# Conditioned low-rank GELU layer followed by a top-4 mixture-of-experts feed-forward network

A Trainium2 kernel in raw Bass, and a series of changes to it. Each change is traced through the code, then its result is given.

Sixteen batches of 512 tokens pass in 64 slots of 128 through a layer with a low-rank term and GELU, and a router picks four of sixteen experts for each token. Pool scatters every GELU row by indirect DMA into per-expert rings in the DRAM tensor `xg` and records tiles of rows in `table`. The sync engine loads those tiles `LAG - 2` steps behind the slots. TensorE runs the two expert matmuls on values split into high and low parts, the Scalar and Vector engines empty PSUM, and Pool scatters the results into `yt` for a final sum. Each engine runs its own instruction stream, and only counting semaphores order them, with 16 added for each DMA.

## The inputs

The reference program's inputs, by name, type and shape:

~~~text
x: float32 [16, 512, 512]
fside_Bx1x1024x16_0: float32 [16, 1, 512, 16]
cond_1024: float32 [16, 512]
L0_cond_W: float32 [512, 512]
L0_cond_fc_bias: float32 [512]
L0_ffn_w_router: float32 [512, 16]
L0_ffn_b_router: float32 [16]
L0_ffn_w1: float32 [2048, 512]
L0_ffn_b1: float32 [2048]
L0_ffn_w2: float32 [512, 2048]
L0_ffn_b2: float32 [512]
~~~

## The kernel

This version passes the check below. Parts that the changes do not touch are left out, as marked.

~~~python
from contextlib import ExitStack
import concourse.bass as bass
from concourse import mybir
P = 128
NB = 16
NTOK = 512
D = 512
NE = 16
KC = D // P
TOPK = 4
ROWS = NB * NTOK
TILE = 512
FULL = (ROWS * TOPK - NE * (TILE - 1) + TILE - 1) // TILE
HALF = TILE // 2
HALVES = (ROWS * TOPK - FULL * TILE + NE * (HALF - 1)) // HALF
NTILE = FULL + (HALVES + 1) // 2
SLOTS = 4 * NB
LAG = 28
RING = 12
LRING = RING * TILE
LREG = LRING + TILE // 2
W = D + 16
RANK = 16
SUM = 256
NSUM = ROWS // SUM
ZP = 6 * RANK
ZB = ZP + 2
WARM = 48
PRE = 46
LATE = 36
MORE = 39, 43, 55
EARLY = 12
AHEAD = EARLY + 8
ALU = mybir.AluOpType
ACT = mybir.ActivationFunctionType
AX = mybir.AxisListType
F32 = mybir.dt.float32
F32R = mybir.dt.float32r
BF16 = mybir.dt.bfloat16
I32 = mybir.dt.int32
LOWRANK_SCALE = 1.0 / (512 * 16)
HI, LO = 0, 1
def unlocked_by(j):
    return (j + 19) // 4 - 1 if j < FULL else NB
def chunks(j):
    return 2 if j == NTILE - 1 and HALVES % 2 == 1 else 4
def experts(j):
    return 1 if j < FULL else chunks(j) // 2
def x_buffer(s):
    return s if s < 4 else s % 2
def x_in(s):
    return 16 if s < 4 else 16 * ((s - 4) // 2 + 2)
def row_buffer(b):
    return b % 3 if b < 6 else b % 2
def rows_sent(b):
    return 64 * sum(row_buffer(i) == row_buffer(b) for i in range(b + 1))
def rows_before(b):
    return max((i for i in range(b) if row_buffer(i) == row_buffer(b)), default=None)
def result_buffers():
    used, at = [], {}
    for j in range(NTILE):
        n = 2 if j < LATE else 3 if j < MORE[0] or j >= MORE[2] else 4 if j < MORE[1] else 5
        used.append(min(range(n), key=lambda k: (at.get(k, -1), k)))
        at[used[-1]] = j
    return used
RESULT_BUFFER = result_buffers()
def result_buffer(j):
    return RESULT_BUFFER[j]
def results_sent(j):
    return 16 * sum(chunks(i) for i in range(j + 1) if result_buffer(i) == result_buffer(j))
def results_before(j):
    return max((i for i in range(j) if result_buffer(i) == result_buffer(j)), default=None)
def turn_counts():
    batch, tile, n, taken = {}, {}, 0, []
    for s in range(LAG + NTILE):
        if 1 <= s <= SLOTS:
            batch[s - 1] = n
            taken.append(None)
            n += 1
        if 0 <= s - LAG + 1 < NTILE:
            for c in range(chunks(s - LAG + 1)):
                tile[s - LAG + 1, c] = n
                taken.append(len(tile))
                n += 1
    return batch, tile, taken
TURN_BATCH, TURN_TILE, TAKEN = turn_counts()
def rows_in(j):
    return sum(16 * (experts(i) + 1) for i in range(j % 2, j + 1, 2))
def per_half(j):
    return sum(experts(i) for i in range(j + 1))
def adaln_ffn(nc, xT, xrow, fvT, fuT, cond, fc, wT, wrT, br, w1T, b1T, w2T, b2R, outT):
    with ExitStack() as ctx:
        def sb(name, shape, dt):
            return ctx.enter_context(nc.sbuf_tensor(name, shape, dt))
        def sem(name):
            return ctx.enter_context(nc.semaphore(name))
        xg = nc.dram_tensor("xg", (LREG * NE, W), F32, kind="Internal").ap()
        yt = nc.dram_tensor("yt", (ROWS * TOPK, D), F32, kind="Internal").ap()
        table = nc.dram_tensor("table", (P, 8), I32, kind="Internal").ap()
        gbd = nc.dram_tensor("gbd", (NB, D), F32, kind="Internal").ap()
        w1f = sb("w1f", [P, NE, D], F32)
# ... lines 102 to 118 left out
        ones = sb("ones", [P, P], BF16)
        base = sb("base", [P, NE], BF16)
        tokid = sb("tokid", [P, SLOTS], I32)
        b1c = sb("b1c", [P, NE], F32)
        brc = sb("brc", [P, 1], F32)
# ... lines 124 to 129 left out
        lrec = sb("lrec", [P, 4], F32)
        prob = sb("prob", [P, 4, NE + 4], F32)
        top = sb("top", [P, 4, 8], F32)
        rep = sb("rep", [P, 4, NE + 4], F32)
        keep = sb("keep", [P, 4, NE], BF16)
        msum = sb("msum", [P, NE], F32)
        macc = sb("macc", [P, NE], BF16)
        lim = sb("lim", [P, NE], F32)
        ix = sb("ix", [P, 3, 4, TOPK], I32)
        thr = sb("thr", [NE, NE], F32)
        cmp = sb("cmp", [NE, NE], F32)
        small = sb("small", [NE, 12], F32)
        tpair = sb("tpair", [NE, 2], BF16)
        tpos = sb("tpos", [NE, 1], I32)
        tval = sb("tval", [NE, 2, 4], I32)
        thalf = sb("thalf", [NE, 2], I32)
        hoff = sb("hoff", [NE, 2], F32)
        tzero = sb("tzero", [P, 2, 4], I32)
        tabi = sb("tabi", [P, 2, 2, 4], I32)
        order = sb("order", [P, 2], I32)
        above = sb("above", [P, 4, TOPK - 1], F32)
        kth = sb("kth", [P, 4], F32)
        idd = sb("idd", [P, 4], F32)
        skip = sb("skip", [P, 4], F32)
        warm = sb("warm", [P, 1], F32)
        ids = sb("ids", [P, 8, 4], I32)
        pace = sb("pace", [P, 16], F32)
        lay = [ctx.enter_context(nc.psum_tensor(f"lay{c}", [P, 512], F32)) for c in range(2)]
        trn = [ctx.enter_context(nc.psum_tensor(f"trn{c}", [P, 512], F32)) for c in range(2)]
        hid = ctx.enter_context(nc.psum_tensor("hid", [P, 512], F32))
        rps = ctx.enter_context(nc.psum_tensor("rps", [P, 512], F32))
        yps = [ctx.enter_context(nc.psum_tensor(f"yps{c}", [P, 512], F32)) for c in range(2)]
        over, slot, stop8 = lexp, lsub, top
        fcr = ys[0:NE, 0, 0, :]
        gb = ys[0:NE, 0, 1, :]
        wst = gr[:, 0, :, 0:D]
        spare, ebase, cnt, fold, fnew, isnew, tover, tdif, twice, tsec, tnum, tskip = (
            small[:, n:n + 1] for n in range(12))
        lgT = fu[:, :]
        gs = stx[:, 2:4, :].rearrange("p n d -> p (n d)").rearrange("p (k t) -> p k t", k=KC)
        wls = w2l[:, 0:8, :].rearrange("p (k h) d -> p k h d", h=2)
        uw = w2l[0:ZB, 12, :]
        zs = w2l[0:ZB, 13, :]
        vw = w2l[:, 14, 0:KC * 6 * RANK].rearrange("p (k a h r) -> p k a h r", k=KC, a=3, h=2)
        w2h = xs[:, :, :, :, :].rearrange("p n k h t -> p (n k h) t")
        w1x = (w1c, w2c)
        grows = [grow[:, n, :, :] for n in range(2)]
        grows.append(ys[:, :, :, :].rearrange("p n c d -> p (n c d)")[:, 8 * D - 4 * W:].rearrange("p (q w) -> p q w", w=W))
        growis = [g.bitcast(I32) for g in grows]
        yss = (ys[:, 0, :, :], ys[:, 1, :, :], stx, grow[:, 0, :, 0:D], grow[:, 1, :, 0:D])
        b2f = fu
# ... lines 181 to 183 left out
        xin = ([w2f[:, 2 * m:2 * m + 2, :] for m in range(8)]
               + [grow[:, n, 2 * m:2 * m + 2, 0:D] for n in range(2) for m in range(2)]
               + [gr[:, n, 2 * m:2 * m + 2, 0:D] for n in range(2) for m in range(2)]
               + [w1f[:, 2 * m:2 * m + 2, :] for m in range(8)])
        gri = gr[:, :, :, :].bitcast(I32)
        s_w = [sem(f"s_w_{k}") for k in range(KC)]
        s_x = [sem(f"s_x_{n}") for n in range(4)]
        s_fv, s_fu, s_c, s_br, s_gb, s_ws, s_t0, s_tb, s_pad, s_b2 = (
            sem(n) for n in ("s_fv", "s_fu", "s_c", "s_br", "s_gb", "s_ws", "s_t0", "s_tb", "s_pad", "s_b2"))
        s_sc = [[sem(f"s_sc_{n}_{q}") for q in range(4)] for n in range(3)]
        s_y = [sem(f"s_y_{n}") for n in range(5)]
        s_yin = [sem(f"s_yin_{n}") for n in range(len(yin))]
        s_xr = [sem(f"s_xr_{n}") for n in range(len(xin))]
        s_out = [sem(f"s_out_{n}") for n in range(4)]
        s_last = [sem(f"s_last_{n}") for n in range(2)]
        s_gr = [sem(f"s_gr_{n}") for n in range(2)]
        g_z, g_id, g_up, g_tok, g_k, g_s, g_pace = (
            sem(n) for n in ("g_z", "g_id", "g_up", "g_tok", "g_k", "g_s", "g_pace"))
        p_z, p_w, p_r, p_lt, p_rk, p_cnt, p_pos, p_tn, p_f1, p_y = (
            sem(n) for n in ("p_z", "p_w", "p_r", "p_lt", "p_rk", "p_cnt", "p_pos", "p_tn", "p_f1", "p_y"))
        a_wh, a_xh, a_v, a_u, a_z, a_gel, a_exp, a_tn, a_hv, a_hh, a_w1, a_w2, a_p2, a_one, a_y = (
            sem(n) for n in ("a_wh", "a_xh", "a_v", "a_u", "a_z", "a_gel", "a_exp", "a_tn", "a_hv", "a_hh",
                             "a_w1", "a_w2", "a_p2", "a_one", "a_y"))
        v_c, v_gb, v_wl, v_xl, v_v, v_u, v_z, v_tn, v_id, v_lg, v_k, v_sub, v_keep, v_ms = (
            sem(n) for n in ("v_c", "v_gb", "v_wl", "v_xl", "v_v", "v_u", "v_z", "v_tn", "v_id", "v_lg",
                             "v_k", "v_sub", "v_keep", "v_ms"))
        v_sv, v_macc, v_ix, v_ta, v_tb, v_hl, v_w1, v_w2, v_p2, v_y, v_one, v_cnt, v_sum = (
            sem(n) for n in ("v_sv", "v_macc", "v_ix", "v_ta", "v_tb", "v_hl", "v_w1", "v_w2", "v_p2", "v_y", "v_one", "v_cnt", "v_sum"))
        block = ctx.enter_context(nc.Block())
        @block.sync
        def _(sp):
            def load_x(s):
                if s >= 4:
                    sp.wait_ge(v_xl, s - 3 if s < 6 else s - 1)
                sp.dma_start(stx[:, x_buffer(s), :], xT[s]).then_inc(s_x[x_buffer(s)], 16)
            def load_v(b):
                if b > 0:
                    sp.wait_ge(v_v, b)
                sp.dma_start(fv[:, :, :], fvT[b]).then_inc(s_fv, 16)
            def load_u(b):
                if b > 0:
                    sp.wait_ge(v_u, b)
                if b > 1:
                    sp.wait_ge(p_lt, b - 1)
                sp.dma_start(fu[0:ZP, :], fuT[b]).then_inc(s_fu, 16)
                sp.dma_start(fu[ZP:ZB, :], gbd[b:b + 1, :].broadcast_to([2, D])).then_inc(s_fu, 16)
# ... lines 230 to 241 left out
            for dst, src in ((brc[0:NE, :], br), (wrz[:, :, 0:NE], wrT), (b1c[:, :], b1T)):
                sp.dma_start(dst, src).then_inc(s_br, 16)
            sp.wait_ge(g_z, 5)
            sp.dma_start(table, tzero[:, :, :].rearrange("p h f -> p (h f)")).then_inc(s_t0, 16)
            r = [sp.alloc_register(f"r_sp{n}") for n in range(4)]
            def load_tile(j):
                b = unlocked_by(j)
                if j >= FULL:
                    sp.wait_ge(s_tb, 16 * (NB + 2))
                    b = NB - 1
                else:
                    sp.wait_ge(s_tb, 16 * (b + 1))
                n, size = (experts(j), HALF) if j >= FULL else (1, TILE)
                at = []
                for h in range(n):
                    sp.reg_load(r[2 * (j % 2) + h], table[j:j + 1, 4 * h + 1:4 * h + 2])
                    at.append(sp.snap(r[2 * (j % 2) + h], min_val=0, max_val=LREG * NE - size))
                for i in range(b + 1):
                    if i + 3 > b or i == 5:
                        for q in range(4):
                            sp.wait_ge(s_sc[row_buffer(i)][q], rows_sent(i))
                if j >= FULL:
                    sp.wait_ge(s_pad, 16 * NE)
                if j < 2:
                    sp.wait_ge(v_wl, KC)
                else:
                    sp.wait_ge(p_tn, TURN_TILE[j - 2, 3] + 1)
                    sp.wait_ge(v_id, j - 1)
                    sp.wait_ge(v_w1, per_half(j - 2))
                for h in range(n):
                    sp.dma_start(gr[:, j % 2, size // P * h:size // P * (h + 1), :], xg[bass.DynSlice(at[h], size), :].rearrange(
                        "(p c) d -> p c d", p=P)).then_inc(s_gr[j % 2], 16)
                sp.dma_start(tabi[:, j % 2, :, :].rearrange("p h f -> p (h f)"),
                             table[j:j + 1, :].broadcast_to([P, 8])).then_inc(s_gr[j % 2], 16)
            def load_sum(i):
                n = len(xin)
                if i >= n:
                    sp.wait_ge(v_sum, 2 * (i - n) + 2)
                sp.dma_start(xin[i % n], xrow[i * SUM:(i + 1) * SUM, :].rearrange(
                    "(p h) d -> p h d", p=P)).then_inc(s_xr[i % n], 16)
            def load_parts(i):
                sp.dma_start(yin[i % len(yin)], yt[i * SUM * TOPK:(i + 1) * SUM * TOPK, :].rearrange(
                    "(p r) d -> p r d", p=P)).then_inc(s_yin[i % len(yin)], 16)
            for s in range(LAG + NTILE):
                b, q = divmod(s, 4)
                j = s - LAG
                if s + 6 < SLOTS:
                    load_x(s + 6)
                if q == 2 and b + 1 < NB:
                    load_u(b + 1)
                if q == 2 and b + 2 < NB:
                    load_v(b + 2)
                if 2 <= s < 2 + NE:
                    sp.dma_start(w1f[:, s - 2, :], w1T[s - 2]).then_inc(s_ws, 16)
                    sp.dma_start(w2f[:, s - 2, :], w2T[s - 2]).then_inc(s_ws, 16)
                if LAG <= s < LAG + 3 * NE and (s - LAG) % 3 == 0:
                    e = (s - LAG) // 3
                    sp.dma_start(xg[e * LREG:e * LREG + HALF, :],
                                 xrow.rearrange("r d -> (r d)")[0:HALF * W].rearrange("(r d) -> r d", d=W)
                                 ).then_inc(s_pad, 16)
                if 0 <= j + 2 < NTILE:
                    load_tile(j + 2)
                if s == SLOTS + 16:
                    sp.wait_ge(p_tn, TURN_BATCH[SLOTS - 1] + 1)
                    sp.wait_ge(v_ix, NB)
                    sp.wait_ge(v_p2, NE)
                    sp.wait_ge(v_w2, PRE)
                    sp.wait_ge(p_lt, NB)
                    sp.wait_ge(v_u, NB)
                    sp.dma_start(b2f[:, :], b2R).then_inc(s_b2, 16)
                if s == SLOTS + 16 + 8:
                    for n in (3, 4):
                        sp.wait_ge(s_y[n], results_sent(max(i for i in range(NTILE) if result_buffer(i) == n)))
                if SLOTS + 16 <= s < SLOTS + 16 + EARLY:
                    load_sum(s - SLOTS - 16)
            for n, j in enumerate((NTILE - 2, NTILE - 1)):
                sp.wait_ge(p_tn, TURN_TILE[j, chunks(j) - 1] + 1)
                sp.wait_ge(v_id, j + 1)
                for m in range(2):
                    load_sum(EARLY + 2 * n + m)
            sp.wait_ge(v_w1, per_half(NTILE - 1))
            for i in range(EARLY + 4, len(xin)):
                load_sum(i)
            sp.wait_ge(p_y, 4 * NTILE - 4 + chunks(NTILE - 1))
            for j in range(NTILE - 3, NTILE):
                sp.wait_ge(s_y[result_buffer(j)], results_sent(j))
            def load_last(h):
                sp.dma_start(yin[(NSUM - 1) % len(yin)][:, 4 * h:4 * h + 4, :],
                             yt[(NSUM - 1) * SUM * TOPK:NSUM * SUM * TOPK, :].rearrange(
                                 "(p r) d -> p r d", p=P)[:, 4 * h:4 * h + 4, :]).then_inc(s_last[h], 16)
            for i in range(len(yin)):
# ... lines 333 to 354 left out
        def _(pool):
            pool.memset(idf[:, :], 0.0).then_inc(g_z, 1)
            pool.memset(upper[:, :], 0.0).then_inc(g_z, 1)
            pool.memset(base[:, :], 0.0).then_inc(g_z, 1)
            pool.memset(tzero[:, :, 0:2], 0).then_inc(g_z, 1)
            pool.memset(tzero[:, :, 2:4], HALF).then_inc(g_z, 1)
            pool.wait_ge(g_z, 5)
            pool.affine_select(out=idf[:, :], in_=idf[:, :], compare_op=ALU.not_equal, fill=1.0, base=0,
                               pattern=[[-1, P]], channel_multiplier=1).then_inc(g_id, 1)
            pool.affine_select(out=upper[:, :], in_=upper[:, :], compare_op=ALU.is_ge, fill=1.0, base=0,
                               pattern=[[-1, P]], channel_multiplier=1).then_inc(g_up, 1)
            for p, each, first in ((0, LRING, 0), (32, HALF, HALF), (64, 0, 1)):
                pool.wait_ge(g_up, 1 + p // 32)
                pool.iota(base[p:p + 1, :], [[each, NE]], base=first, channel_multiplier=0,
                          allow_small_or_imprecise_dtypes=True).then_inc(g_up, 1)
            pool.wait_ge(g_up, 4)
            pool.iota(tokid[:, :], [[TOPK * P, SLOTS]], base=0, channel_multiplier=TOPK).then_inc(g_tok, 1)
            pool.iota(thr[:, :], [[TILE, NE]], base=TILE, channel_multiplier=0,
                      allow_small_or_imprecise_dtypes=True).then_inc(g_k, 1)
            pool.iota(spare[:, :], [[0, 1]], base=96, channel_multiplier=1,
                      allow_small_or_imprecise_dtypes=True).then_inc(g_k, 1)
            pool.iota(ebase[:, :], [[0, 1]], base=HALF, channel_multiplier=LREG,
                      allow_small_or_imprecise_dtypes=True).then_inc(g_k, 1)
            pool.iota(tval[:, :, 0], [[0, 2]], base=0, channel_multiplier=1).then_inc(g_k, 1)
            pool.memset(tval[:, :, 1:4], 0).then_inc(g_k, 1)
            pool.iota(twice[:, :], [[0, 1]], base=2 * 96, channel_multiplier=2,
                      allow_small_or_imprecise_dtypes=True).then_inc(g_k, 1)
            pool.iota(hoff[:, :], [[HALF, 2]], base=0, channel_multiplier=0,
                      allow_small_or_imprecise_dtypes=True).then_inc(g_k, 1)
            pool.iota(lim[:, :], [[LREG, NE]], base=LREG, channel_multiplier=0,
                      allow_small_or_imprecise_dtypes=True).then_inc(g_k, 1)
            pool.iota(order[:, :], [[1, 2]], base=0, channel_multiplier=2).then_inc(g_k, 1)
            pool.memset(sumk[:, :], 0.0).then_inc(g_s, 1)
            for k in range(KC):
                pool.wait_ge(g_s, k + 1)
                pool.affine_select(out=sumk[:, :], in_=sumk[:, :], compare_op=ALU.not_equal, fill=1.0, base=-2 * NE * k,
                                   pattern=[[-1, NE]], channel_multiplier=1).then_inc(g_s, 1)
            paced = [0]
            def rest():
                if paced[0] > 0:
                    pool.wait_ge(g_pace, paced[0])
                pool.memset(pace[:, :], 0.0).then_inc(g_pace, 1)
                paced[0] += 1
            def place_rows(b, q):
                pool.wait_ge(v_ix, b + 1)
                j = 4 * (b - RING + 3) - 1
                if j >= 0:
                    pool.wait_ge(s_gr[j % 2], 32 * (j // 2 + 1))
                    pool.wait_ge(s_gr[1 - j % 2], 32 * ((j - 1) // 2 + 1))
                for k in range(TOPK):
                    pool.indirect_dma_start(
                        out=xg, out_offset=bass.IndirectOffsetOnAxis(ap=ix[:, row_buffer(b), q, k:k + 1], axis=0),
                        in_=grows[row_buffer(b)][:, q, :], in_offset=None).then_inc(s_sc[row_buffer(b)][q], 16)
                    rest()
            def place_tiles(n):
                pool.wait_ge(v_tb, n + 1)
                if n == 0:
                    pool.wait_ge(s_t0, 16)
                else:
                    pool.wait_ge(s_tb, 16 * n)
                if n < NB:
                    pool.indirect_dma_start(out=table, out_offset=bass.IndirectOffsetOnAxis(ap=tpos[:, 0:1], axis=0),
                                            in_=tval[:, :, :].rearrange("e h f -> e (h f)"),
                                            in_offset=None).then_inc(s_tb, 16)
                    return
                for h in range(2):
                    pool.indirect_dma_start(out=table.rearrange("r (h f) -> (r h) f", h=2),
                                            out_offset=bass.IndirectOffsetOnAxis(ap=thalf[:, h:h + 1], axis=0),
                                            in_=tval[:, h, :], in_offset=None).then_inc(s_tb, 16)
            def send(j, c):
                if c % 2 == 0:
                    pool.wait_ge(a_y, 2 * j + c // 2 + 1)
                else:
                    pool.wait_ge(v_y, 2 * j + c // 2 + 1)
                pool.indirect_dma_start(
                    out=yt, out_offset=bass.IndirectOffsetOnAxis(ap=ids[:, j % 8, c:c + 1], axis=0),
                    in_=yss[result_buffer(j)][:, c, :], in_offset=None, bounds_check=ROWS * TOPK - 1,
                    oob_is_err=False).then_inc(s_y[result_buffer(j)], 16)
                rest()
            for s in range(LAG + NTILE + 2):
                b, q = divmod(s, 4)
                j = s - LAG - 2
                first = s <= LAG + 2 or SLOTS + 3 <= s
                if 0 <= s - 7 < SLOTS and first:
                    place_rows((s - 7) // 4, (s - 7) % 4)
                if 0 <= j < NTILE:
                    for c in range(chunks(j)):
                        send(j, c)
                if 0 <= s - 7 < SLOTS and not first:
                    place_rows((s - 7) // 4, (s - 7) % 4)
                if q == 0 and 2 <= b <= NB:
                    place_tiles(b - 2)
                if s == 4 * (NB + 1) + 1:
                    place_tiles(NB - 1)
                if s == 4 * (NB + 1) + 4:
                    place_tiles(NB)
        @block.scalar
        def _(act):
            r = [act.alloc_register(f"r_act{n}") for n in range(6)]
            def split_w(k):
                act.wait_ge(s_w[k], 16)
                act.activation(wls[:, k, HI, :], wst[:, k, :], ACT.Copy).then_inc(a_wh, 1)
            def split_x(s):
                b, q = divmod(s, 4)
                act.wait_ge(s_x[x_buffer(s)], x_in(s))
                if b >= 2:
                    act.wait_ge(p_w, 4 * (b - 1))
                act.activation(xs[:, b % 2, :, HI, q * P:(q + 1) * P],
                               stx[:, x_buffer(s), :].rearrange("p (k t) -> p k t", k=KC), ACT.Copy).then_inc(a_xh, 1)
            def split_v(b):
                act.wait_ge(s_fv, 16 * (b + 1))
                if b > 0:
                    act.wait_ge(p_z, b)
                act.activation(vw[:, :, :, HI, :], fv[:, :, :].unsqueeze(2).broadcast_to([P, KC, 3, RANK]),
                               ACT.Copy).then_inc(a_v, 1)
            def split_u(b):
                act.wait_ge(s_fu, 32 * (b + 1))
                if b > 0:
                    act.wait_ge(p_w, 4 * b)
                act.activation(uw[:, :], fu[0:ZB, :], ACT.Copy).then_inc(a_u, 1)
            def split_z(b):
                act.wait_ge(p_z, b + 1)
                if b > 0:
                    act.wait_ge(p_w, 4 * b)
                act.activation(zs[0:ZP, :], hid[0:ZP, :], ACT.Copy, scale=LOWRANK_SCALE).then_inc(a_z, 1)
            def gelu(s):
                b, q = divmod(s, 4)
                if rows_before(b) is not None:
                    act.wait_ge(s_sc[row_buffer(b)][q], rows_sent(rows_before(b)))
                act.wait_ge(p_w, s + 1)
                act.activation(grows[row_buffer(b)][:, q, 0:D], lay[s % 2][:, :], ACT.Gelu).then_inc(a_gel, 1)
            def take_batch(s):
                n, h = TURN_BATCH[s], s % 2
                act.wait_ge(p_tn, n + 1)
                if s >= 2:
                    act.wait_ge(p_r, s // 2)
                else:
                    act.wait_ge(v_xl, 4)
                act.activation(gs[:, :, h * P:(h + 1) * P], trn[n % 2][:, :].rearrange("p (k t) -> p k t", k=KC),
                               ACT.Copy).then_inc(a_tn, 1)
            def take_tile(j, c):
                n = TURN_TILE[j, c]
                act.wait_ge(p_tn, n + 1)
                if j > 0:
                    act.wait_ge(p_f1, j)
                act.activation(gsb[:, :, HI, c * P:(c + 1) * P],
                               trn[n % 2][:, :].rearrange("p (k t) -> p k t", k=KC), ACT.Copy).then_inc(a_tn, 1)
            def split_w1(j, h):
                if j == 0:
# ... lines 504 to 514 left out
            def presplit_w2(e):
                act.wait_ge(p_w, SLOTS)
                act.activation(w2h[:, e, :], w2f[:, e, :], ACT.Copy).then_inc(a_p2, 1)
            def hidden(j, e):
                act.wait_ge(p_f1, j + 1)
                if j > 0:
                    act.wait_ge(v_hl, j)
                n = TILE if j < FULL else HALF
                for h in range(len(e)):
                    act.activation(hv[:, h * n:(h + 1) * n], hid[:, h * n:(h + 1) * n], ACT.Relu,
                                   bias=b1c[:, bass.DynSlice(e[h], 1)]).then_inc(a_hv, 1)
            def split_hidden(j):
                act.wait_ge(a_hv, per_half(j))
                if j > 0:
                    act.wait_ge(p_y, 4 * j)
                n = chunks(j) * P
                act.activation(hh[:, 0:n], hv[:, 0:n], ACT.Copy).then_inc(a_hh, 1)
            def split_w2(j, e):
                if j > 0:
                    act.wait_ge(p_y, 4 * j)
                act.activation(w2c[:, HI, :], w2f[:, bass.DynSlice(e, 1), :].rearrange("p a d -> p (a d)"),
                               ACT.Copy).then_inc(a_w2, 1)
            def result(j, c):
# ... lines 538 to 544 left out
                elif result_buffer(j) > 2:
                    b = NB - 5 + result_buffer(j)
                    for q in range(4):
                        act.wait_ge(s_sc[row_buffer(b)][q], rows_sent(b))
                if j == 1:
                    for q in range(4):
                        act.wait_ge(s_sc[2][q], rows_sent(5))
                act.activation(yss[result_buffer(j)][:, c, :], yps[c % 2][:, :], ACT.Copy).then_inc(a_y, 1)
            for dst, src in ((gb, cond), (fcr, fc)):
                act.dma_start(dst, src).then_inc(s_c, 16)
# ... lines 555 to 608 left out
        def _(dve):
            chain = [0]
            def step(ins):
                chain[0] += 1
                ins.then_inc(v_k, 1)
                dve.wait_ge(v_k, chain[0])
            def four(make):
                for q in range(4):
                    chain[0] += 1
                    make(q).then_inc(v_k, 1)
                dve.wait_ge(v_k, chain[0])
            r = [dve.alloc_register(f"r_dve{n}") for n in range(6)]
            def split_w(k):
                dve.wait_ge(a_wh, k + 1)
                dve.tensor_tensor(wls[:, k, LO, :], wst[:, k, :], wls[:, k, HI, :].bitcast(F32),
                                  ALU.subtract).then_inc(v_wl, 1)
            def split_x(s):
                b, q = divmod(s, 4)
                cols = slice(q * P, (q + 1) * P)
                dve.wait_ge(a_xh, s + 1)
                dve.tensor_tensor(xs[:, b % 2, :, LO, cols], stx[:, x_buffer(s), :].rearrange("p (k t) -> p k t", k=KC),
                                  xs[:, b % 2, :, HI, cols].bitcast(F32), ALU.subtract).then_inc(v_xl, 1)
            def split_v(b):
                dve.wait_ge(a_v, b + 1)
                dve.tensor_tensor(vw[:, :, :, LO, :], fv[:, :, :].unsqueeze(2).broadcast_to([P, KC, 3, RANK]),
                                  vw[:, :, :, HI, :].bitcast(F32), ALU.subtract).then_inc(v_v, 1)
            def split_u(b):
                dve.wait_ge(a_u, b + 1)
                dve.tensor_tensor(uw[64:ZB - 1, :], fu[64:ZB - 1, :], uw[64:ZB - 1, :].bitcast(F32),
                                  ALU.subtract).then_inc(v_u, 1)
            def split_z(b):
                dve.wait_ge(a_z, b + 1)
                dve.scalar_tensor_tensor(zs[32:64, :], hid[32:64, :], LOWRANK_SCALE, zs[32:64, :].bitcast(F32),
                                         ALU.mult, ALU.subtract).then_inc(v_z, 1)
            def take_tile(j, c):
                n = TURN_TILE[j, c]
                dve.wait_ge(a_tn, n + 1)
                dve.tensor_tensor(gsb[:, :, LO, c * P:(c + 1) * P],
                                  trn[n % 2][:, :].rearrange("p (k t) -> p k t", k=KC),
                                  gsb[:, :, HI, c * P:(c + 1) * P].bitcast(F32), ALU.subtract).then_inc(v_tn, 1)
            def take_ids(j):
# ... lines 650 to 665 left out
                dve.scalar_tensor_tensor(ids[:, j % 8, :], skip[:, :], float(TOPK * ROWS), idd[:, :],
                                         ALU.mult, ALU.max).then_inc(v_id, 1)
            def logits(b):
                dve.wait_ge(p_r, 2 * b + 2)
                if b > 0:
                    dve.wait_ge(p_lt, b)
                dve.tensor_scalar(lgT, rps[:, :], brc[:, 0:1], None, ALU.add).then_inc(v_lg, 1)
            def choose(b):
                lgs = rps[:, 256:256 + 4 * NE].rearrange("p (q e) -> p q e", q=4)
                dve.wait_ge(p_lt, b + 1)
                step(dve.tensor_reduce(lmax[:, :], lgs, AX.X, ALU.max))
                dve.tensor_tensor(lsub[:, :, :], lgs, lmax[:, :].unsqueeze(2).broadcast_to([P, 4, NE]),
                                  ALU.subtract).then_inc(v_sub, 1)
            def choose_rest(b):
# ... lines 680 to 687 left out
                if b > 0:
                    dve.wait_ge(p_rk, b)
                dve.tensor_scalar(keep[:, :, :], rep[:, :, 0:NE], -1.5, None, ALU.is_lt).then_inc(v_keep, 1)
                dve.wait_ge(v_keep, b + 1)
                dve.tensor_reduce(msum[:, :], keep[:, :, :].rearrange("p q e -> p e q"), AX.X,
                                  ALU.add).then_inc(v_ms, 1)
            def place(b):
                dve.wait_ge(p_rk, b + 1)
                at = rps[:, 384:384 + 4 * NE].rearrange("p (q e) -> p q e", q=4)
                if b == 0:
                    dve.wait_ge(g_k, 9)
                step(dve.tensor_tensor(over[:, :, :], at, lim[:, :].unsqueeze(1).broadcast_to([P, 4, NE]), ALU.is_gt))
                dve.scalar_tensor_tensor(slot[:, :, :], over[:, :, :], -float(LRING), at,
# ... lines 701 to 706 left out
                if b == 0:
                    dve.wait_ge(g_tok, 1)
                if rows_before(b) is not None:
                    for q in range(4):
                        dve.wait_ge(s_sc[row_buffer(b)][q], rows_sent(rows_before(b)))
                step(dve.tensor_copy(growis[row_buffer(b)][:, :, D], tokid[:, 4 * b:4 * b + 4]))
                step(dve.tensor_scalar(growis[row_buffer(b)][:, :, D + 1:D + 4], stop8[:, :, 0:TOPK - 1], -1.0, None, ALU.add))
                dve.tensor_scalar(ix[:, row_buffer(b), :, :], stop8[:, :, 0:TOPK], -1.0, None, ALU.add).then_inc(v_ix, 1)
            def full_tiles(b):
                dve.wait_ge(p_cnt, b + 1)
                dve.tensor_copy(cnt[:, :], rps[0:NE, 450:451]).then_inc(v_cnt, 1)
                dve.wait_ge(v_cnt, b + 1)
                step(dve.tensor_scalar(cmp[:, :], thr[:, :], cnt[:, 0:1], None, ALU.is_le))
                step(dve.tensor_reduce(fnew[:, :], cmp[:, :], AX.X, ALU.add))
                step(dve.tensor_tensor(isnew[:, :], fnew[:, :], fold[:, :], ALU.subtract))
                step(dve.tensor_copy(tpair[:, 0:1], fold[:, :]))
                dve.tensor_copy(tpair[:, 1:2], isnew[:, :]).then_inc(v_ta, 1)
            def partial_tiles():
                step(dve.scalar_tensor_tensor(cnt[:, :], fold[:, :], -float(TILE), cnt[:, :], ALU.mult, ALU.add))
                step(dve.tensor_scalar(isnew[:, :], cnt[:, :], 0.5, None, ALU.is_gt))
                step(dve.tensor_scalar(tsec[:, :], cnt[:, :], HALF + 0.5, None, ALU.is_gt))
                step(dve.tensor_tensor(tnum[:, :], isnew[:, :], tsec[:, :], ALU.add))
                step(dve.tensor_scalar(tpair[:, 0:1], fold[:, :], 2.0, None, ALU.mult))
                dve.tensor_copy(tpair[:, 1:2], tnum[:, :]).then_inc(v_ta, 1)
            def list_ends(n):
                if n == 0:
                    dve.wait_ge(g_k, 9)
                else:
                    dve.wait_ge(s_tb, 16 * n)
                step(dve.tensor_scalar(tover[:, :], fold[:, :], RING - 0.5, -float(LRING), ALU.is_gt, ALU.mult))
                step(dve.scalar_tensor_tensor(tover[:, :], fold[:, :], float(TILE), tover[:, :], ALU.mult, ALU.add))
                step(dve.tensor_tensor(tover[:, :], tover[:, :], ebase[:, :], ALU.add))
# ... lines 739 to 747 left out
            def half_rows():
# ... lines 749 to 760 left out
                step(dve.tensor_scalar(tval[:, 1, 1:2], tover[:, :], -float(HALF), None, ALU.add))
                dve.tensor_scalar(tval[:, 1, 3:4], tover[:, :], -1.0, None, ALU.add).then_inc(v_tb, 1)
            def split_w1(j, h):
                if j == 0:
# ... lines 765 to 772 left out
            def presplit_w2(e):
                dve.wait_ge(p_w, SLOTS)
                dve.wait_ge(a_p2, e + 1)
                dve.tensor_tensor(w2l[:, e, :], w2f[:, e, :], w2h[:, e, :].bitcast(F32), ALU.subtract).then_inc(v_p2, 1)
            def split_w2(j, e):
                dve.wait_ge(a_w2, j + 1)
                dve.tensor_tensor(w2c[:, LO, :], w2f[:, bass.DynSlice(e, 1), :].rearrange("p a d -> p (a d)"),
                                  w2c[:, HI, :].bitcast(F32), ALU.subtract).then_inc(v_w2, 1)
            def hidden(j):
                dve.wait_ge(a_hh, j + 1)
                n = chunks(j) * P
                dve.tensor_tensor(hl[:, 0:n], hv[:, 0:n], hh[:, 0:n].bitcast(F32), ALU.subtract).then_inc(v_hl, 1)
            def result(j, c):
# ... lines 786 to 791 left out
                elif result_buffer(j) > 2:
                    b = NB - 5 + result_buffer(j)
                    for q in range(4):
                        dve.wait_ge(s_sc[row_buffer(b)][q], rows_sent(b))
                if j == 1 or (j == 0 and c == 3):
                    for q in range(4):
                        dve.wait_ge(s_sc[2][q], rows_sent(5))
                dve.tensor_copy(yss[result_buffer(j)][:, c, :], yps[c % 2][:, :]).then_inc(v_y, 1)
            def with_bias(i):
                dve.wait_ge(s_xr[i % len(xin)], 16 * (i // len(xin) + 1))
                x = xin[i % len(xin)]
                chain[0] += 1
                dve.tensor_tensor(x, x, b2f[:, :].unsqueeze(1).broadcast_to([P, 2, D]), ALU.add).then_inc(v_k, 1)
            def total(i):
                x, y = xin[i % len(xin)], yin[i % len(yin)]
                dve.wait_ge(s_yin[i % len(yin)], 16 * (i // len(yin) + 1))
                if i > 0:
                    dve.wait_ge(v_sum, 2 * i)
# ... lines 810 to 836 left out
            dve.memset(grow[:, :, :, D:W], 0.0).then_inc(v_c, 1)
            dve.memset(grows[2][:, :, D:W], 0.0).then_inc(v_c, 1)
            dve.memset(hv[ZP:P, :], 1.0).then_inc(v_one, 1)
            step(dve.memset(prob[:, :, :], -1.0))
# ... lines 841 to 914 left out
        def _(pe):
# ... lines 916 to 929 left out
            def layer(s):
# ... lines 931 to 942 left out
                pe.wait_ge(a_one, 1)
                pe.matmul(lay[s % 2][:, :], zs[:, cols], uw[:, :], start=False, stop=True).then_inc(p_w, 1)
            def wait_taken(n):
                if n >= 0 and TAKEN[n] is None:
                    pe.wait_ge(a_tn, n + 1)
                elif n >= 0:
                    pe.wait_ge(v_tn, TAKEN[n])
            def turn_batch(s):
                b, q = divmod(s, 4)
# ... lines 952 to 958 left out
            def router(s):
                b, half = divmod(s // 2, 2)
                pe.wait_ge(a_tn, TURN_BATCH[s] + 1)
                if s == 1:
                    pe.wait_ge(s_br, 48)
# ... lines 964 to 971 left out
            def turn_logits(b):
                pe.wait_ge(v_lg, b + 1)
                pe.wait_ge(g_s, KC + 1)
                for q in range(4):
                    last = pe.matmul(rps[:, 256 + q * NE:256 + (q + 1) * NE], lgT[:, q * P:(q + 1) * P], sumk[:, :],
                                     start=True, stop=True)
                last.then_inc(p_lt, 1)
            def ranks(b):
                pe.wait_ge(v_keep, b + 1)
                pe.wait_ge(g_up, 4)
                if b > 0:
                    pe.wait_ge(v_macc, b)
# ... lines 984 to 991 left out
            def counts(b):
                pe.wait_ge(v_macc, b + 1)
                pe.matmul(rps[0:NE, 450:451], macc[:, :], ones[:, 0:1], start=True, stop=True).then_inc(p_cnt, 1)
            def positions(n):
                pe.wait_ge(v_ta, n + 1)
                if n > 0:
                    pe.wait_ge(v_tb, n)
                pe.matmul(rps[0:NE, 452:453], ones[0:NE, 0:NE], tpair[:, 0:1], start=True, stop=False)
                pe.matmul(rps[0:NE, 452:453], upper[0:NE, 0:NE], tpair[:, 1:2], start=False,
                          stop=True).then_inc(p_pos, 1)
# ... lines 1002 to 1017 left out
            def ffn1(j):
                pe.wait_ge(v_w1, per_half(j))
                pe.wait_ge(a_tn, TURN_TILE[j, chunks(j) - 1] + 1)
                if j > 0:
                    pe.wait_ge(a_hv, per_half(j - 1))
                pe.wait_ge(v_z, min((j + LAG) // 4 + 1, NB))
                n = TILE if j < FULL else HALF
                parts = [slice(h * n, (h + 1) * n) for h in range(experts(j))]
                for h, cols in enumerate(parts):
                    for k in range(KC):
                        for a in (HI, LO):
                            pe.matmul(hid[:, cols], w1x[h][:, a, k * P:(k + 1) * P], gsb[:, k, HI, cols],
                                      start=(h == 0 and k == 0 and a == HI), stop=False)
                pe.wait_ge(v_tn, TAKEN[TURN_TILE[j, chunks(j) - 1]])
                for h, cols in enumerate(parts):
                    for k in range(KC):
# ... lines 1034 to 1036 left out
            def second(j, c):
                if j < PRE:
                    return w2c[:, HI, :], w2c[:, LO, :]
                e = expert[j][c // 2 if j >= FULL else 0]
                return [w[:, bass.DynSlice(e, 1), :].rearrange("p a d -> p (a d)") for w in (w2h, w2l)]
            def ffn2(j, c):
# ... lines 1043 to 1049 left out
                if n >= 2:
                    pe.wait_ge(a_y if c % 2 == 0 else v_y, n // 2)
                w = second(j, c)
                for i, (hx, a) in enumerate(((hh, HI), (hh, LO), (hl, HI))):
                    last = pe.matmul(yps[c % 2][:, :], hx[:, c * P:(c + 1) * P], w[a],
                                     start=(i == 0), stop=(i == 2))
                last.then_inc(p_y, 1)
            pe.wait_ge(g_id, 1)
            pe.wait_ge(v_c, 6)
            for _ in range(WARM):
# ... lines 1060 to 1092 left out
def kernel(**inputs):
# ... lines 1094 to 1097 left out
    a = {k: _np.asarray(v) for k, v in inputs.items()}
    def lay(v):
        return _np.ascontiguousarray(v)
    f = a["fside_Bx1x1024x16_0"][:, 0]
# ... lines 1102 to 1117 left out
    args = [nc.dram_tensor(n, v.shape, _mybir.dt.from_np(v.dtype), kind="ExternalInput").ap()
            for n, v in arrays.items()]
    args.append(nc.dram_tensor("outT", (8192, 512), _mybir.dt.float32, kind="ExternalOutput").ap())
# ... lines 1121 to 1124 left out
~~~

## The check

Each version is built for the chip and then run in the instruction-level simulator with its race detector on. The run must end, and the outputs must be finite and agree with the reference within bounds. A version can fail by a data race (a PSUM bank conflict among them), a semaphore race, a deadlock, NaN or inf, wrong values, a read of memory that it has not written, or a refusal by the build. The simulator fills memory that was never written with NaN and refuses most reads of bytes that still belong to an earlier tile.

## Change 1, to the kernel above

~~~diff
--- before.py
+++ after.py
@@ -391,10 +391,9 @@
                                    pattern=[[-1, NE]], channel_multiplier=1).then_inc(g_s, 1)
             paced = [0]
             def rest():
-                if paced[0] > 0:
-                    pool.wait_ge(g_pace, paced[0])
                 pool.memset(pace[:, :], 0.0).then_inc(g_pace, 1)
                 paced[0] += 1
+                pool.wait_ge(g_pace, paced[0])
             def place_rows(b, q):
                 pool.wait_ge(v_ix, b + 1)
                 j = 4 * (b - RING + 3) - 1
~~~

The change moves the `g_pace` wait in `rest()` from before the next `pace` memset to directly after the current one, using the count that includes it. Two things are to be checked: whether each `g_pace` target equals the number of memsets already issued, and whether holding the queue after every scatter in `place_rows` and `send` leaves no cycle of waits with the other engines.

`rest()` now issues `pool.memset(pace[:, :], 0.0).then_inc(g_pace, 1)`, then runs `paced[0] += 1`, then `pool.wait_ge(g_pace, paced[0])`. `paced[0]` starts at 0, so call n makes increment n and waits for n. `place_rows` is called for 64 slots with four scatters each, 256 calls. `send` runs for 71 tiles of four chunks and a last one of two, 286 calls. The targets therefore run from 1 to 542, each equal to the memsets issued. Memset n + 1 is issued only after memset n has completed, so the writes of `pace` are ordered.

The memset takes no input and waits for no other engine. The scatter ahead of it reports to `s_sc` or `s_y`, so the new wait does not hold until rows land. The wait needs only a Pool instruction that is already in front of it. Its edge runs from Pool to Pool, while the targets on `v_ix`, `s_gr`, `a_y` and `v_y` stay as they were. A circle with the other engines needs an edge out to another engine, and this wait adds none.

Verdict: it passes the check.

Result: the version passed the check.

## Change 2, to the kernel above

~~~diff
--- before.py
+++ after.py
@@ -142,6 +142,7 @@
         tpair = sb("tpair", [NE, 2], BF16)
         tpos = sb("tpos", [NE, 1], I32)
         tval = sb("tval", [NE, 2, 4], I32)
+        hval = sb("hval", [NE, 2, 4], I32)
         thalf = sb("thalf", [NE, 2], I32)
         hoff = sb("hoff", [NE, 2], F32)
         tzero = sb("tzero", [P, 2, 4], I32)
@@ -153,12 +154,14 @@
         skip = sb("skip", [P, 4], F32)
         warm = sb("warm", [P, 1], F32)
         ids = sb("ids", [P, 8, 4], I32)
-        pace = sb("pace", [P, 16], F32)
+        pace = sb("pace", [P, 4], F32)
         lay = [ctx.enter_context(nc.psum_tensor(f"lay{c}", [P, 512], F32)) for c in range(2)]
         trn = [ctx.enter_context(nc.psum_tensor(f"trn{c}", [P, 512], F32)) for c in range(2)]
         hid = ctx.enter_context(nc.psum_tensor("hid", [P, 512], F32))
         rps = ctx.enter_context(nc.psum_tensor("rps", [P, 512], F32))
         yps = [ctx.enter_context(nc.psum_tensor(f"yps{c}", [P, 512], F32)) for c in range(2)]
+        turned = [trn[0], trn[1], lay[0]]
+        second_out = [yps[0], yps[1], lay[1], rps]
         over, slot, stop8 = lexp, lsub, top
         fcr = ys[0:NE, 0, 0, :]
         gb = ys[0:NE, 0, 1, :]
@@ -299,7 +302,9 @@
                     sp.dma_start(xg[e * LREG:e * LREG + HALF, :],
                                  xrow.rearrange("r d -> (r d)")[0:HALF * W].rearrange("(r d) -> r d", d=W)
                                  ).then_inc(s_pad, 16)
-                if 0 <= j + 2 < NTILE:
+                if j in (-4, -2):
+                    load_tile(j // 2 + 2)
+                if 2 <= j + 2 < NTILE:
                     load_tile(j + 2)
                 if s == SLOTS + 16:
                     sp.wait_ge(p_tn, TURN_BATCH[SLOTS - 1] + 1)
@@ -375,8 +380,9 @@
                       allow_small_or_imprecise_dtypes=True).then_inc(g_k, 1)
             pool.iota(ebase[:, :], [[0, 1]], base=HALF, channel_multiplier=LREG,
                       allow_small_or_imprecise_dtypes=True).then_inc(g_k, 1)
-            pool.iota(tval[:, :, 0], [[0, 2]], base=0, channel_multiplier=1).then_inc(g_k, 1)
-            pool.memset(tval[:, :, 1:4], 0).then_inc(g_k, 1)
+            for values in (tval, hval):
+                pool.iota(values[:, :, 0], [[0, 2]], base=0, channel_multiplier=1).then_inc(g_k, 1)
+                pool.memset(values[:, :, 1:4], 0).then_inc(g_k, 1)
             pool.iota(twice[:, :], [[0, 1]], base=2 * 96, channel_multiplier=2,
                       allow_small_or_imprecise_dtypes=True).then_inc(g_k, 1)
             pool.iota(hoff[:, :], [[HALF, 2]], base=0, channel_multiplier=0,
~~~

The change adds `hval` with its own fills, narrows `pace`, lists PSUM tensors in `turned` and `second_out`, and issues `load_tile(0)` and `load_tile(1)` earlier. Two things are to be checked: whether the `g_k` waits for 9 still order `lim` and the other constants before their readers, and whether the earlier `load_tile` waits depend only on work the sync queue has already fed.

Pool now makes eleven `g_k` increments: `thr`, `spare`, `ebase`, two for `tval`, two for `hval`, `twice`, `hoff`, `lim`, `order`. `dve.wait_ge(g_k, 9)` reaches only `hoff`, while `place(0)` reads `lim`, the tenth. Another chain covers it. `sumk` is built on Pool after `order`, `turn_logits(0)` waits for all five of its increments with `pe.wait_ge(g_s, KC + 1)`, and `choose(0)` waits on `p_lt` for that product, from which batch 0's `keep` and ranks follow. By the Trainium skill's GPSIMD Engine Reference, a core finishes its share of one instruction before the next, and completion needs all eight cores. The fifth `g_s` therefore means that `lim` and `order` are written.

`j in (-4, -2)` means steps 24 and 26. Tile 0 needs batches through 3, slots to 15; tile 1 needs batch 4, slots to 19. `load_x`, earlier in each step, has fed slots through 30 and 32, and `load_u` batches through 6 and 7. Pool scatters batch 4 in its steps 23 to 26, before its first `send` at 30, and takes `s_gr` waits only from batch 10. The work waited for is already fed.

Verdict: it passes the check.

Result: the version passed the check.

## Change 3, on top of change 1

~~~diff
--- before.py
+++ after.py
@@ -153,7 +153,6 @@
         skip = sb("skip", [P, 4], F32)
         warm = sb("warm", [P, 1], F32)
         ids = sb("ids", [P, 8, 4], I32)
-        pace = sb("pace", [P, 16], F32)
         lay = [ctx.enter_context(nc.psum_tensor(f"lay{c}", [P, 512], F32)) for c in range(2)]
         trn = [ctx.enter_context(nc.psum_tensor(f"trn{c}", [P, 512], F32)) for c in range(2)]
         hid = ctx.enter_context(nc.psum_tensor("hid", [P, 512], F32))
@@ -197,8 +196,7 @@
         s_out = [sem(f"s_out_{n}") for n in range(4)]
         s_last = [sem(f"s_last_{n}") for n in range(2)]
         s_gr = [sem(f"s_gr_{n}") for n in range(2)]
-        g_z, g_id, g_up, g_tok, g_k, g_s, g_pace = (
-            sem(n) for n in ("g_z", "g_id", "g_up", "g_tok", "g_k", "g_s", "g_pace"))
+        g_z, g_id, g_up, g_tok, g_k, g_s = (sem(n) for n in ("g_z", "g_id", "g_up", "g_tok", "g_k", "g_s"))
         p_z, p_w, p_r, p_lt, p_rk, p_cnt, p_pos, p_tn, p_f1, p_y = (
             sem(n) for n in ("p_z", "p_w", "p_r", "p_lt", "p_rk", "p_cnt", "p_pos", "p_tn", "p_f1", "p_y"))
         a_wh, a_xh, a_v, a_u, a_z, a_gel, a_exp, a_tn, a_hv, a_hh, a_w1, a_w2, a_p2, a_one, a_y = (
@@ -389,11 +387,6 @@
                 pool.wait_ge(g_s, k + 1)
                 pool.affine_select(out=sumk[:, :], in_=sumk[:, :], compare_op=ALU.not_equal, fill=1.0, base=-2 * NE * k,
                                    pattern=[[-1, NE]], channel_multiplier=1).then_inc(g_s, 1)
-            paced = [0]
-            def rest():
-                pool.memset(pace[:, :], 0.0).then_inc(g_pace, 1)
-                paced[0] += 1
-                pool.wait_ge(g_pace, paced[0])
             def place_rows(b, q):
                 pool.wait_ge(v_ix, b + 1)
                 j = 4 * (b - RING + 3) - 1
@@ -404,7 +397,6 @@
                     pool.indirect_dma_start(
                         out=xg, out_offset=bass.IndirectOffsetOnAxis(ap=ix[:, row_buffer(b), q, k:k + 1], axis=0),
                         in_=grows[row_buffer(b)][:, q, :], in_offset=None).then_inc(s_sc[row_buffer(b)][q], 16)
-                    rest()
             def place_tiles(n):
                 pool.wait_ge(v_tb, n + 1)
                 if n == 0:
@@ -429,7 +421,6 @@
                     out=yt, out_offset=bass.IndirectOffsetOnAxis(ap=ids[:, j % 8, c:c + 1], axis=0),
                     in_=yss[result_buffer(j)][:, c, :], in_offset=None, bounds_check=ROWS * TOPK - 1,
                     oob_is_err=False).then_inc(s_y[result_buffer(j)], 16)
-                rest()
             for s in range(LAG + NTILE + 2):
                 b, q = divmod(s, 4)
                 j = s - LAG - 2
~~~

The change deletes `pace`, `g_pace` and `rest()`, so the scatters in `place_rows` and `send` follow one another without the memset or its `g_pace` wait between them. Two things are to be checked: whether every use of the scattered rows and their source buffers waits for full `s_sc` or `s_y` totals, and whether no remaining access relied on the `g_pace` wait for its order.

Each `place_rows(b, q)` adds four times 16 to `s_sc[row_buffer(b)][q]`, and `rows_sent(b)` is 64 times the batches that buffer has held. `gelu` and `place` wait for `rows_sent(rows_before(b))` before they refill `grows` and `ix`, so two batches never mix on one count. `load_tile` waits for the last three batches, plus batch 5 for the third buffer, before it reads `xg`. `send` adds 16 per chunk, as `results_sent` counts. Sync waits for the full totals of result buffers 3 and 4 at `SLOTS + 16 + 8`, and of the last three tiles, one in each of buffers 0 to 2, ahead of its loop over `yin`. The diff leaves all these lines in place.

`rest()` waited on Pool for a count of its own memsets. No scatter adds to `g_pace`, so a finished memset told nothing of whether a scatter had landed. Buffer, memset and wait go together, which removes the only SBUF writes in Pool's loop. The waits on `v_ix`, `s_gr`, `v_tb`, `s_tb`, `a_y` and `v_y` still stand before the DMAs they guard.

Verdict: it passes the check.

Result: the version passed the check.

## Change 4, on top of change 1

~~~diff
--- before.py
+++ after.py
@@ -392,8 +392,6 @@
             paced = [0]
             def rest():
                 pool.memset(pace[:, :], 0.0).then_inc(g_pace, 1)
-                paced[0] += 1
-                pool.wait_ge(g_pace, paced[0])
             def place_rows(b, q):
                 pool.wait_ge(v_ix, b + 1)
                 j = 4 * (b - RING + 3) - 1
~~~

The change removes the `g_pace` wait and its counter update from `rest()`, leaving the memset of `pace` after each scatter. Two things are to be checked: whether successive memsets of the same `pace` bytes are ordered as the race detector requires, and whether the scatters in `place_rows` and `send` remain ordered against other accesses of `xg`, `yt` and their source buffers.

`rest()` now consists of `pool.memset(pace[:, :], 0.0).then_inc(g_pace, 1)` alone. `place_rows(0, 0)` runs at `s` = 7. It waits on `v_ix` once, and `4 * (b - RING + 3) - 1` is -37, so it takes no `s_gr` wait. Pool then issues the scatter for `k` = 0, a memset, the scatter for `k` = 1 and a second memset. Both memsets write all 16 columns of `pace`. Between them stands one `indirect_dma_start` and no wait, so the first `g_pace` increment is never awaited. For `sumk`, by contrast, each `affine_select` waits on `g_s` for the previous write. The second write of `pace` has no such edge to the first, which is a data race.

A chip would not be harmed: by the Trainium skill's GPSIMD Engine Reference, each core keeps to its own 16 partitions and takes instructions in turn, and both memsets store 0.0.

The scatters keep their `s_sc` and `s_y` counts and their `v_ix`, `s_gr`, `a_y` and `v_y` waits, so the unordered accesses are those of `pace`.

Verdict: it fails with a data race.

Result: the version failed with a data race.

~~~text
RaceCondition: Single-core race (core 0)
WRITE(pace) without proper synchronization with prior op WRITE(pace) which is Pool instruction #32, but this WRITE is only synchronized with Pool instructions through #30.
Prior Instruction I-2757 :  PL Memset out=[dt.float32@pace_set:[[16, 128], [1, 16]]] mode=Const constant=0  update:S[g_pace]++1
Current Instruction I-2761 :  PL Memset out=[dt.float32@pace_set:[[16, 128], [1, 16]]] mode=Const constant=0  update:S[g_pace]++1
~~~

## Change 5, on top of change 3

~~~diff
--- before.py
+++ after.py
@@ -387,16 +387,16 @@
                 pool.wait_ge(g_s, k + 1)
                 pool.affine_select(out=sumk[:, :], in_=sumk[:, :], compare_op=ALU.not_equal, fill=1.0, base=-2 * NE * k,
                                    pattern=[[-1, NE]], channel_multiplier=1).then_inc(g_s, 1)
-            def place_rows(b, q):
+            def rows_chosen(b):
                 pool.wait_ge(v_ix, b + 1)
                 j = 4 * (b - RING + 3) - 1
                 if j >= 0:
                     pool.wait_ge(s_gr[j % 2], 32 * (j // 2 + 1))
                     pool.wait_ge(s_gr[1 - j % 2], 32 * ((j - 1) // 2 + 1))
-                for k in range(TOPK):
-                    pool.indirect_dma_start(
-                        out=xg, out_offset=bass.IndirectOffsetOnAxis(ap=ix[:, row_buffer(b), q, k:k + 1], axis=0),
-                        in_=grows[row_buffer(b)][:, q, :], in_offset=None).then_inc(s_sc[row_buffer(b)][q], 16)
+            def place_row(b, q, k):
+                pool.indirect_dma_start(
+                    out=xg, out_offset=bass.IndirectOffsetOnAxis(ap=ix[:, row_buffer(b), q, k:k + 1], axis=0),
+                    in_=grows[row_buffer(b)][:, q, :], in_offset=None).then_inc(s_sc[row_buffer(b)][q], 16)
             def place_tiles(n):
                 pool.wait_ge(v_tb, n + 1)
                 if n == 0:
@@ -425,13 +425,16 @@
                 b, q = divmod(s, 4)
                 j = s - LAG - 2
                 first = s <= LAG + 2 or SLOTS + 3 <= s
-                if 0 <= s - 7 < SLOTS and first:
-                    place_rows((s - 7) // 4, (s - 7) % 4)
-                if 0 <= j < NTILE:
-                    for c in range(chunks(j)):
+                if 0 <= s - 7 < SLOTS:
+                    rows_chosen((s - 7) // 4)
+                    for k in range(TOPK):
+                        if first:
+                            place_row((s - 7) // 4, (s - 7) % 4, k)
+                for c in range(TOPK):
+                    if 0 <= j < NTILE and c < chunks(j):
                         send(j, c)
-                if 0 <= s - 7 < SLOTS and not first:
-                    place_rows((s - 7) // 4, (s - 7) % 4)
+                    if 0 <= s - 7 < SLOTS:
+                        place_row((s - 7) // 4, (s - 7) % 4, c)
                 if q == 0 and 2 <= b <= NB:
                     place_tiles(b - 2)
                 if s == 4 * (NB + 1) + 1:
~~~

The change splits `place_rows` into `rows_chosen`, which waits, and `place_row`, which issues one scatter, and interleaves those scatters with the `send` calls of a step. Two things are to be checked: whether `rows_chosen` waiting ahead of `send` cannot block work that its own semaphores need, and whether each `b`, `q`, `k` is scattered exactly once, so that `s_sc` matches `rows_sent`.

`rows_chosen(b)` computes `4 * (b - RING + 3) - 1`, which is 4b - 37, and takes the `s_gr` waits only from b = 10. The sends held behind it then are for tile 4b - 23 or later, at least 14 tiles after the one it waits for. At `s` = 7 the value is -37 and `j` is -23, so no `send` is held at all.

At `s` = 7, `first` is true because 7 is at most `LAG + 2` = 30. The loop `for k in range(TOPK)` issues `place_row(0, 0, k)` for k = 0 to 3. The loop over `c` then calls `place_row((s - 7) // 4, (s - 7) % 4, c)` with no test of `first`, so all four go out again with the same `ix` columns. The repeat of k = 0 writes the same `xg` rows, and no wait for 16 on `s_sc[0][0]` separates them. The Trainium skill's page DMA: Bandwidth & Descriptors says that a shared queue does not order two DMAs' writes. This is a write-write race.

A second fault follows: `s_sc[0][0]` receives 128 where `rows_sent(0)` is 64, which frees `grow` early for batch 3. That needs scatters to land first, so the repeat is met earlier.

Verdict: it fails with a data race.

Result: the version failed with a data race.

~~~text
RaceCondition: Single-core race (core 0)
WRITE(xg) without proper synchronization with prior op WRITE(xg) that updates s_sc_0_0 to 16, but this WRITE only waited on s_sc_0_0 >= 0. Both are SDMA packets (numbered per (queue, engine) ring, over the whole run, in the order their producers registered them): prior is packet #0 on SWDGE queue 0 (qPoolDynamic) engine 0; current is packet #4 on SWDGE queue 0 (qPoolDynamic) engine 0: same ring (engine 0), but no packet from #0 up to (not including) #4 carries DMB or WB, and a bit on the later packet itself orders nothing before it. Remedy: DMB or WB on the earlier packet (or one between them) [cut]
[cut]
~~~
